# A change to a kernel

A Trainium2 kernel in Tile for eight cores. Each change is traced through the code before it is run; then its result is given, and at the end why.

## The inputs

From the reference program:

~~~python
kernel_name = 'mk_prb_d1_jaxref_r4_dbcecd'
_drawn_inputs = setup_float32
def setup_float32(seed: int=0):
    np.random.seed(seed)
    _w = jnp.asarray
    def _L0_attn_setup():
        import jax, jax.numpy as jnp
        import numpy as np
        B, L, D_IN, D_OUT, H, WIN = (1, 512, 256, 256, 16, 64)
        D_H = D_OUT // H
        key = jax.random.key(0)
        ks = jax.random.split(key, 5)
        s = 0.02
        return {'x': jax.random.normal(ks[0], (B, L, D_IN), dtype=jnp.float32), 'Wq': jax.random.normal(ks[1], (D_IN, D_OUT), dtype=jnp.float32) * s, 'Wk': jax.random.normal(ks[2], (D_IN, D_OUT), dtype=jnp.float32) * s, 'Wv': jax.random.normal(ks[3], (D_IN, D_OUT), dtype=jnp.float32) * s, 'Wo': jax.random.normal(ks[4], (D_OUT, D_IN), dtype=jnp.float32) * s}
    _L0_attn_in = _L0_attn_setup()
    def _L0_ffn_setup():
        import jax, jax.numpy as jnp
        import numpy as np
        EPS = 1e-06
        LN_EPS = 1e-05
        def _absmean_core(W):
            gamma = jnp.mean(jnp.abs(W)) + EPS
            Ws = W / gamma
            Wq = jnp.sign(Ws) * jnp.minimum(jnp.round(jnp.abs(Ws)), 1.0)
            return (Wq, gamma)
        @jax.custom_vjp
        def absmean(W):
            return _absmean_core(W)[0]
        def _absmean_fwd(W):
            Wq, gamma = _absmean_core(W)
            return (Wq, gamma)
        def _absmean_bwd(gamma, g):
            return (g / gamma,)
        absmean.defvjp(_absmean_fwd, _absmean_bwd)
        def layernorm(x, w, b, eps=LN_EPS):
            mu = jnp.mean(x, axis=-1, keepdims=True)
            var = jnp.mean((x - mu) ** 2, axis=-1, keepdims=True)
            return (x - mu) * jax.lax.rsqrt(var + eps) * w + b
        key = jax.random.key(0)
        k1, k2, k3 = jax.random.split(key, 3)
        d, h = (256, 1024)
        B, T = (8, 512)
        return {'x': jax.random.normal(k1, (B, T, d), jnp.float32), 'W_fc': jax.random.normal(k2, (h, d), jnp.float32), 'ln_w': jnp.ones((h,), jnp.float32), 'ln_b': jnp.zeros((h,), jnp.float32), 'W_proj': jax.random.normal(k3, (d, h), jnp.float32)}
    _L0_ffn_in = _L0_ffn_setup()
    _d = {'L0_attn_x': _L0_attn_in['x'], 'L0_attn_Wq': _L0_attn_in['Wq'], 'L0_attn_Wk': _L0_attn_in['Wk'], 'L0_attn_Wv': _L0_attn_in['Wv'], 'L0_attn_Wo': _L0_attn_in['Wo'], 'L0_ffn_W_fc': _L0_ffn_in['W_fc'], 'L0_ffn_ln_w': _L0_ffn_in['ln_w'], 'L0_ffn_ln_b': _L0_ffn_in['ln_b'], 'L0_ffn_W_proj': _L0_ffn_in['W_proj']}
    _x0 = _d['L0_attn_x']
    _d['L0_attn_x'] = jax.random.normal(jax.random.fold_in(jax.random.key(0), 1), (8, 512, 256), dtype=_x0.dtype)
    del _x0
    return _d
def setup_float32(seed=0):
    import zlib
    import numpy as np
    out = dict(_drawn_inputs(seed))
    spreads = {'L0_ffn_ln_w': (1.0, 0.2), 'L0_ffn_ln_b': (0.0, 0.1)}
    factors = {'L0_attn_Wq': 8.0, 'L0_attn_Wk': 8.0, 'L0_attn_Wv': 8.0, 'L0_attn_Wo': 8.0}
    for name, (base, spread) in spreads.items():
        noise = np.random.default_rng([zlib.crc32(name.encode()), seed]).standard_normal(out[name].shape)
        drawn = base * np.exp(spread * noise) if base else spread * noise
        out[name] = jnp.asarray(drawn.astype(out[name].dtype))
    for name, factor in factors.items():
        out[name] = (out[name] * factor).astype(out[name].dtype)
    return out
def setup_inputs():
    return {k: jnp.asarray(v).astype(jnp.bfloat16) for k, v in setup_float32(0).items()}
~~~

## The kernel

This version passes the check below.

~~~python
import concourse.bass as bass
import concourse.tile as tile
from concourse import mybir
from concourse.libnrt import (
    PhysicalAddress,
    get_dma_mask_from_physical,
    logical_to_physical_core_id,
)
FP32 = mybir.dt.float32
BF16 = mybir.dt.bfloat16
ALU = mybir.AluOpType
ACTF = mybir.ActivationFunctionType
ENG = mybir.EngineType
ALL8 = ("core_a", "core_b", "hbm")
CHIP = [list(range(8))]
def input_shard_spec():
    return {
        "L0_attn_x": (ALL8, None, None),
        "L0_ffn_W_fc": (ALL8, None),
        "L0_ffn_W_proj": (None, ALL8),
        "L0_ffn_ln_w": (ALL8,),
        "L0_ffn_ln_b": (ALL8,),
    }
def _root_of(arm):
    r = arm.logical % 8
    return logical_to_physical_core_id(arm.logical - r, arm.node_id_4, trn_type="TRN2")
def kernel(tc, ins, outs):
    nc = tc.nc
    out = outs[0]
    x = ins["L0_attn_x"]
    with (
        tc.sbuf_pool(name="const", bufs=1) as cp,
        tc.sbuf_pool(name="big", bufs=1) as bp,
        tc.sbuf_pool(name="work", bufs=4) as wp,
        tc.psum_pool(name="psc", bufs=2) as psc,
        tc.psum_pool(name="pmm", bufs=2) as pmm,
        tc.psum_pool(name="ppc", bufs=2) as ppc,
        tc.manual_schedule(engines={ENG.PE, ENG.Activation, ENG.DVE, ENG.Pool, ENG.SP}),
    ):
        x_sb = bp.tile([128, 4, 256], BF16, name="x_sb")
        xv = x[0].rearrange("(t p) d -> p t d", p=128)
        wfc = bp.tile([128, 256], BF16, name="wfc")
        wpj = bp.tile([128, 2, 128], BF16, name="wpj")
        W = {n: bp.tile([128, 2, 256], BF16, name=n) for n in ("Wq", "Wk", "Wv", "Wo")}
        lw2 = cp.tile([128, 2], BF16, name="lw2")
        def load_w(e, n):
            e.dma_start(out=W[n][:], in_=ins["L0_attn_" + n][:, :].rearrange("(c p) n -> p c n", p=128))
        nc.sync.dma_start(out=x_sb[:, 0:2], in_=xv[:, 0:2])
        nc.scalar.dma_start(out=x_sb[:, 2:4], in_=xv[:, 2:4])
        nc.sync.dma_start(out=wfc[:], in_=ins["L0_ffn_W_fc"][:, :])
        nc.scalar.dma_start(out=wpj[:], in_=ins["L0_ffn_W_proj"][:, :].rearrange("(c p) h -> p c h", p=128))
        load_w(nc.sync, "Wq")
        load_w(nc.sync, "Wk")
        load_w(nc.sync, "Wv")
        nc.sync.dma_start(out=lw2[:, 0:1], in_=ins["L0_ffn_ln_w"][:].unsqueeze(1))
        nc.sync.dma_start(out=lw2[:, 1:2], in_=ins["L0_ffn_ln_b"][:].unsqueeze(1))
        load_w(nc.sync, "Wo")
        wz = cp.tile([128, 512], BF16, name="wz")
        nc.vector.memset(wz[:], 0.0)
        ones = cp.tile([128, 128], BF16, name="ones")
        nc.vector.memset(ones[:], 1.0)
        zm = cp.tile([128, 64], BF16, name="zm")
        nc.vector.memset(zm[:], -20.0)
        hm_a = cp.tile([128, 2, 4], FP32, name="hm_a")
        nc.vector.memset(hm_a[:], 0.25)
        onesf = cp.tile([128, 128], FP32, name="onesf")
        nc.vector.memset(onesf[:], 1.0)
        eps5 = cp.tile([128, 1], FP32, name="eps5")
        nc.vector.memset(eps5[:], 1e-5)
        xnT = bp.tile([128, 2, 512], BF16, name="xnT")
        kT = bp.tile([128, 2, 576], BF16, name="kT")
        nc.vector.memset(kT[:, :, 0:64], 0.0)
        vt = bp.tile([128, 4, 2, 16, 17], BF16, name="vt")
        nc.vector.memset(vt[:, :, 1, :, 16:17], 1.0)
        nc.vector.memset(vt[0:64, 0, 0], 0.0)
        MW = 520
        mine = bp.tile([128, MW], BF16, name="mine")
        nc.vector.memset(mine[:, 512:MW], 1.0 / 1024)
        inv = cp.tile([128, 1], BF16, name="inv")
        nc.vector.memset(inv[:], 1.0 / 1024)
        tot1 = bp.tile([128, 2], FP32, name="tot1")
        tot8 = bp.tile([128, 8, 2], FP32, name="tot8")
        every = bp.tile([128, 8, MW], BF16, name="every")
        recv = [bp.tile([128, 8, 256], BF16, name=f"recv{t}") for t in range(4)]
        mhalf = cp.tile([128, 4], FP32, name="mhalf")
        nc.gpsimd.memset(mhalf[:], -0.5)
        ident = cp.tile([128, 128], BF16, name="ident")
        nc.gpsimd.affine_select(out=ident[:], in_=ones[:], pattern=[[-1, 128]], compare_op=ALU.is_equal,
                                fill=0.0, base=0, channel_multiplier=1)
        hm_b = cp.tile([128, 2, 4], FP32, name="hm_b")
        nc.gpsimd.affine_select(out=hm_b[:], in_=hm_a[:], pattern=[[-64, 2], [-16, 4]], compare_op=ALU.is_ge,
                                fill=0.0, base=0, channel_multiplier=1)
        hm_c = cp.tile([128, 2, 4], FP32, name="hm_c")
        nc.gpsimd.affine_select(out=hm_c[:], in_=hm_b[:], pattern=[[64, 2], [16, 4]], compare_op=ALU.is_ge,
                                fill=0.0, base=15, channel_multiplier=-1)
        mkT = cp.tile([128, 128], BF16, name="mkT")
        for r in range(2):
            p = slice(64 * r, 64 * r + 64)
            nc.gpsimd.affine_select(out=mkT[p, 0:64], in_=zm[p, :], pattern=[[1, 64]], compare_op=ALU.is_ge,
                                    fill=-1e30, base=-1, channel_multiplier=-1)
            nc.gpsimd.affine_select(out=mkT[p, 64:128], in_=zm[p, :], pattern=[[-1, 64]], compare_op=ALU.is_ge,
                                    fill=-1e30, base=0, channel_multiplier=1)
        with tc.collective(replica_groups=CHIP, shared_outs=[tot8[:], every[:]] + [r_[:, 1:8] for r_ in recv], sems=6) as cc:
            junkp = psc.tile([128, 2, 512], FP32, name="junkp", tag="sc")
            for k in range(8):
                nc.tensor.matmul(junkp[:, k % 2], ones[:], wz[:], start=True, stop=True)
            st = wp.tile([128, 4, 6], FP32, name="st")
            mv = wp.tile([128, 4, 2], FP32, name="mv")
            rs = wp.tile([128, 4], FP32, name="rs")
            ve = wp.tile([128, 4], FP32, name="ve")
            xn = bp.tile([128, 4, 256], BF16, name="xn")
            hm = cp.tile([128, 4], FP32, name="hm")
            id2 = cp.tile([128, 64], BF16, name="id2")
            asum = wp.tile([128, 2], FP32, name="asum")
            junk = wp.tile([128, 256], BF16, name="junk")
            junk2 = wp.tile([128, 256], BF16, name="junk2")
            def bn(t):
                nc.vector.bn_stats(st[:, t], x_sb[:, t])
            def ag(t):
                nc.vector.bn_aggr(mv[:, t], st[:, t])
            def rstd(t):
                nc.vector.tensor_scalar(ve[:, t:t + 1], mv[:, t, 1:2], 1e-5, None, ALU.add)
                nc.gpsimd.tensor_tensor(rs[:, t:t + 1], ve[:, t:t + 1], mhalf[:, 0:1], ALU.pow)
            def xnorm(t):
                nc.vector.tensor_scalar(xn[:, t], x_sb[:, t], mv[:, t, 0:1], rs[:, t:t + 1], ALU.subtract, ALU.mult)
            def xtr(t, pool, tag):
                pxt = pool.tile([128, 2, 128], BF16, name="pxt", tag=tag)
                for c in range(2):
                    nc.tensor.transpose(pxt[:, c], xn[:, t, c * 128:(c + 1) * 128], ident[:])
                return pxt
            def xev(t, pxt):
                if t < 2:
                    nc.scalar.copy(xnT[:, :, 128 * t:128 * t + 128], pxt[:])
                else:
                    nc.vector.tensor_copy(xnT[:, :, 128 * t:128 * t + 128], pxt[:])
            nc.scalar.activation(junk[:], wfc[:], ACTF.Abs, accum_out=asum[:, 0:1])
            nc.scalar.activation(junk2[:], wpj[:].rearrange("p c h -> p (c h)"), ACTF.Abs, accum_out=asum[:, 1:2])
            bn(0)
            bn(1)
            ag(0)
            ag(1)
            rstd(0)
            rstd(1)
            bn(2)
            nc.vector.tensor_tensor(hm[:], hm_c[:, 0], hm_c[:, 1], ALU.add)
            bn(3)
            xnorm(0)
            ag(2)
            ag(3)
            rstd(2)
            xnorm(1)
            rstd(3)
            nc.vector.tensor_tensor(id2[:], ident[:, 0:64], ident[:, 64:128], ALU.add)
            xnorm(2)
            xnorm(3)
            xev(0, xtr(0, pmm, "mm"))
            xev(1, xtr(1, pmm, "mm"))
            ptot = psc.tile([128, 2], FP32, name="ptot", tag="sc")
            nc.tensor.matmul(ptot[:], onesf[:], asum[:], start=True, stop=True)
            nc.vector.tensor_copy(tot1[:], ptot[:])
            inc = cc.remote_dma_broadcast_einops(tot8[:], tot1[:], remote_sem=cc.sems[0], repeat="R p f -> S p R f")
            cc.wait_inc(cc.sems[0], inc, acquire=[tot8[:]])
            qm = bp.tile([128, 2, 8, 4, 64], BF16, name="qm")
            qT = bp.tile([128, 2, 512], BF16, name="qT")
            def proj_mm(w, hf, pool, tag):
                pq = pool.tile([128, 2, 256], FP32, name="p" + w, tag=tag)
                for g in range(2):
                    for c in range(2):
                        nc.tensor.matmul(pq[:, g], W[w][:, c, g * 128:(g + 1) * 128],
                                         xnT[:, c, 256 * hf:256 * hf + 256], start=c == 0, stop=c == 1)
                return pq
            def q_evac(pq, hf):
                nc.scalar.copy(qT[:, :, 256 * hf:256 * hf + 256], pq[:])
            def k_evac(pq, hf):
                nc.scalar.copy(kT[:, :, 64 + 256 * hf:320 + 256 * hf], pq[:])
            def q_mask(hf):
                for i in range(4):
                    nc.vector.tensor_scalar(qm[:, :, 4 * hf:4 * hf + 4, i, :],
                                            qT[:, :, 256 * hf:256 * hf + 256].rearrange("p g (b q) -> p g b q", q=64),
                                            hm[:, i:i + 1], None, ALU.mult)
            def v_mm(hf, pool, tag):
                pv = pool.tile([128, 2, 256], FP32, name="pv", tag=tag)
                for u in range(2):
                    t = 2 * hf + u
                    for c in range(2):
                        nc.tensor.matmul(pv[:, u], xnT[:, c, 128 * t:128 * t + 128], W["Wv"][:, c, :], start=c == 0, stop=c == 1)
                return pv
            def v_evac(pv, hf):
                ts = slice(2 * hf, 2 * hf + 2)
                nc.scalar.copy(vt[:, ts, 1, :, 0:16], pv[:].rearrange("p u (h d) -> p u h d", d=16))
                n = 2 - hf
                nc.sync.dma_start(out=vt[64:128, ts, 0], in_=vt[0:64, ts, 1])
                nc.sync.dma_start(out=vt[0:64, 2 * hf + 1:2 * hf + 1 + n, 0], in_=vt[64:128, 2 * hf:2 * hf + n, 1])
            def scores(n):
                t, g = divmod(n, 2)
                ps = psc.tile([128, 2, 4, 2, 64], FP32, name="ps", tag="sc")
                rows = [slice(0, 64), slice(64, 128)]
                for r in range(2):
                    nc.tensor.matmul(ps[:, r].rearrange("p i b q -> p (i b q)"), mkT[rows[r], :],
                                     id2[rows[r], :].unsqueeze(1).to_broadcast([64, 8, 64]),
                                     start=True, stop=False, tile_position=(64 * r, 0))
                for bb in range(2):
                    b = 2 * t + bb
                    for r in range(2):
                        nc.tensor.matmul(ps[:, r, :, bb, :], kT[rows[r], g, 64 * b:64 * b + 128],
                                         qm[rows[r], g, b], start=False, stop=bb == 1, tile_position=(64 * r, 0))
                return ps
            def expo(ps):
                pr = wp.tile([128, 8, 128], BF16, name="pr")
                nc.scalar.activation(pr[:].rearrange("p h q -> p (h q)"), ps[:].rearrange("p r i b q -> p (r i b q)"), ACTF.Exp)
                return pr
            pcs_ = {}
            def pvmm(n, pr):
                t, g = divmod(n, 2)
                if g == 0:
                    pcs_[t] = ppc.tile([128, 2, 8, 17], FP32, name="pc", tag="pc")
                pc = pcs_[t]
                for h in range(8):
                    for bb in range(2):
                        nc.tensor.matmul(pc[64 * bb:64 * bb + 64, g, h, :], pr[:, h, 64 * bb:64 * bb + 64],
                                         vt[:, t, bb, g * 8 + h, :], start=True, stop=True, tile_position=(0, 64 * bb))
            cxs = {}
            cT = bp.tile([128, 4, 2, 128], BF16, name="cT")
            base = bp.tile([128, 4, 256], FP32, name="base")
            rd = bp.tile([128, 4, 2, 8], FP32, name="rd")
            def norm(t):
                pc = pcs_[t]
                cx = wp.tile([128, 2, 8, 16], BF16, name="cx")
                nc.vector.reciprocal(rd[:, t], pc[:, :, :, 16])
                nc.vector.tensor_tensor(cx[:], pc[:, :, :, 0:16], rd[:, t].unsqueeze(3).to_broadcast([128, 2, 8, 16]), ALU.mult)
                cxs[t] = cx
            def ctr(t):
                pt = pmm.tile([128, 2, 128], BF16, name="pt", tag="mm")
                for g in range(2):
                    nc.tensor.transpose(pt[:, g], cxs[t][:, g].rearrange("p h d -> p (h d)"), ident[:])
                nc.vector.tensor_copy(cT[:, t], pt[:])
            def wo(t):
                po = pmm.tile([128, 256], FP32, name="po", tag="mm")
                for c in range(2):
                    nc.tensor.matmul(po[:], cT[:, t, c], W["Wo"][:, c, :], start=c == 0, stop=c == 1)
                nc.vector.tensor_tensor(base[:, t], po[:], x_sb[:, t], ALU.add)
            pr = {}
            pq0 = proj_mm("Wq", 0, ppc, "pc")
            px2 = xtr(2, pmm, "mm")
            px3 = xtr(3, pmm, "mm")
            pk0 = proj_mm("Wk", 0, ppc, "pc")
            pv0 = v_mm(0, psc, "sc")
            pq1 = None
            xev(2, px2)
            xev(3, px3)
            q_evac(pq0, 0)
            k_evac(pk0, 0)
            v_evac(pv0, 0)
            q_mask(0)
            pq1 = proj_mm("Wq", 1, pmm, "mm")
            pk1 = proj_mm("Wk", 1, pmm, "mm")
            q_evac(pq1, 1)
            q_mask(1)
            ps = scores(0)
            pr[0] = expo(ps)
            k_evac(pk1, 1)
            ps = scores(1)
            pr[1] = expo(ps)
            pv1 = v_mm(1, ppc, "pc")
            v_evac(pv1, 1)
            ps = scores(2)
            pr[2] = expo(ps)
            ps = scores(3)
            pr[3] = expo(ps)
            th = wp.tile([128, 2], FP32, name="th")
            nth = wp.tile([128, 2], FP32, name="nth")
            nc.vector.tensor_reduce(th[:], tot8[:].rearrange("p r f -> p f r"), mybir.AxisListType.X, ALU.add)
            nc.vector.tensor_scalar(nth[:], th[:], -0.5 / 262144.0, -0.5e-6, ALU.mult, ALU.add)
            nc.vector.tensor_scalar(th[:], th[:], 0.5 / 262144.0, 0.5e-6, ALU.mult, ALU.add)
            tern = []
            tbs = []
            ws = (wfc[:], wpj[:].rearrange("p c h -> p (c h)"))
            for i in range(2):
                tb = wp.tile([128, 256], BF16, name="tb")
                nc.vector.tensor_scalar(tb[:], ws[i], nth[:, i:i + 1], None, ALU.is_lt)
                tbs.append(tb)
            for i in range(2):
                tt = bp.tile([128, 256], BF16, name=f"tern{i}")
                nc.vector.scalar_tensor_tensor(tt[:], ws[i], th[:, i:i + 1], tbs[i][:], ALU.is_gt, ALU.subtract)
                tern.append(tt)
            pvmm(0, pr[0])
            pvmm(1, pr[1])
            pw = pmm.tile([128, 4, 128], BF16, name="pw", tag="mm")
            for i in range(2):
                for c in range(2):
                    nc.tensor.transpose(pw[:, 2 * i + c], tern[i][:, c * 128:(c + 1) * 128], ident[:])
            tpT = bp.tile([128, 2, 128], BF16, name="tpT")
            nc.vector.tensor_copy(tpT[:], pw[:, 2:4])
            nc.vector.tensor_copy(mine[:, 0:256], pw[:, 0:2].rearrange("p a b -> p (a b)"))
            nc.vector.tensor_scalar(mine[:, 256:512], tpT[:].rearrange("p a b -> p (a b)"), lw2[:, 0:1], None, ALU.mult)
            norm(0)
            ps = scores(4)
            pr[4] = expo(ps)
            pbp = pmm.tile([128, 2, 2], FP32, name="pbp", tag="mm")
            for c in range(2):
                nc.tensor.matmul(pbp[:, :, c], tpT[:, c], lw2[:], start=True, stop=True)
            nc.vector.tensor_copy(mine[:, 513:517], pbp[:].rearrange("p a c -> p (a c)"))
            nc.vector.tensor_tensor(mine[:, 517:519], pbp[:, 0], mine[:, 513:515], ALU.subtract)
            inc = cc.remote_dma_broadcast_einops(every[:], mine[:], remote_sem=cc.sems[1], repeat="R p f -> S p R f")
            cc.wait_inc(cc.sems[1], inc, acquire=[every[:]])
            ps = scores(5)
            pr[5] = expo(ps)
            ctr(0)
            pvmm(2, pr[2])
            pvmm(3, pr[3])
            norm(1)
            wo(0)
            ps = scores(6)
            pr[6] = expo(ps)
            ps = scores(7)
            pr[7] = expo(ps)
            ctr(1)
            pvmm(4, pr[4])
            pvmm(5, pr[5])
            norm(2)
            wo(1)
            def ffn1(t):
                ph = psc.tile([128, 8, 128], FP32, name="ph", tag="sc")
                for j in range(8):
                    for c in range(2):
                        nc.tensor.matmul(ph[:, j], every[:, j, c * 128:(c + 1) * 128], xnT[:, c, 128 * t:128 * t + 128],
                                         start=c == 0, stop=c == 1)
                return ph
            def gelu(ph):
                gT = wp.tile([128, 8, 128], BF16, name="gT")
                nc.scalar.activation(gT[:].rearrange("p j n -> p (j n)"), ph[:].rearrange("p j n -> p (j n)"), ACTF.Gelu)
                return gT
            def sq(gT):
                g2 = wp.tile([128, 8, 128], BF16, name="g2")
                nc.vector.tensor_tensor(g2[:], gT[:], gT[:], ALU.mult)
                return g2
            bsum = wp.tile([128, 6], FP32, name="bsum")
            csc = wp.tile([128, 2], FP32, name="csc")
            b16 = wp.tile([128, 6], BF16, name="b16")
            pb = pmm.tile([128, 2, 256], FP32, name="pb", tag="mm")
            bc = bp.tile([128, 2, 256], FP32, name="bc")
            gT = {}
            g2 = {}
            ph = ffn1(0)
            gT[0] = gelu(ph)
            nc.vector.tensor_reduce(bsum[:], every[:, :, 513:519].rearrange("p r f -> p f r"), mybir.AxisListType.X, ALU.add)
            nc.vector.tensor_copy(b16[:, 0:2], bsum[:, 2:4])
            nc.vector.scalar_tensor_tensor(csc[:], bsum[:, 0:2], -1.0, bsum[:, 4:6], ALU.mult, ALU.subtract)
            nc.vector.tensor_copy(b16[:, 2:4], csc[:])
            nc.vector.tensor_tensor(b16[:, 4:6], csc[:], b16[:, 2:4], ALU.subtract)
            pvmm(6, pr[6])
            pvmm(7, pr[7])
            ctr(2)
            norm(3)
            for c in range(2):
                nc.tensor.matmul(pb[:, 0, c * 128:(c + 1) * 128], b16[:, c:c + 1].to_broadcast([128, 128]), ident[:],
                                 start=True, stop=True)
            for c in range(2):
                for k in range(2):
                    nc.tensor.matmul(pb[:, 1, c * 128:(c + 1) * 128], b16[:, 2 + 2 * k + c:3 + 2 * k + c].to_broadcast([128, 128]),
                                     ident[:], start=k == 0, stop=k == 1)
            nc.scalar.copy(bc[:], pb[:])
            ph = ffn1(1)
            gT[1] = gelu(ph)
            wo(2)
            ctr(3)
            g2[0] = sq(gT[0])
            base2 = {}
            def addbias(t):
                base2[t] = bp.tile([128, 256], FP32, name=f"base2_{t}")
                nc.gpsimd.tensor_tensor(base2[t][:], base[:, t], bc[:, 0], ALU.add)
            for t in range(3):
                addbias(t)
            def ffn2(gT, g2, first):
                pg = pmm.tile([128, 258], FP32, name="pg", tag="mm")
                if first:
                    for k, g_ in enumerate((gT, g2)):
                        for j in range(8):
                            nc.tensor.matmul(pg[:, 256 + k:257 + k], g_[:, j], inv[:], start=j == 0, stop=j == 7)
                n = 256 if first else 257
                for j in range(8):
                    nc.tensor.matmul(pg[:, 0:n], gT[:, j], every[:, j, 256:256 + n], start=j == 0, stop=j == 7)
                if not first:
                    for j in range(8):
                        nc.tensor.matmul(pg[:, 257:258], g2[:, j], inv[:], start=j == 0, stop=j == 7)
                return pg
            def stats(t, pg):
                m2 = wp.tile([128, 1], FP32, name="m2")
                nc.vector.scalar_tensor_tensor(m2[:], pg[:, 256:257], pg[:, 256:257], eps5[:], ALU.mult, ALU.subtract)
                va = wp.tile([128, 1], FP32, name="va")
                nc.vector.tensor_scalar(va[:], pg[:, 257:258], m2[:], 1e-5, ALU.subtract, ALU.max)
                rr = wp.tile([128, 1], FP32, name="rr")
                nc.gpsimd.tensor_tensor(rr[:], va[:], mhalf[:, 0:1], ALU.pow)
                return rr
            def center(t, pg):
                tm = wp.tile([128, 256], FP32, name="tm")
                nc.vector.scalar_tensor_tensor(tm[:], bc[:, 1], pg[:, 256:257], pg[:, 0:256], ALU.mult, ALU.add)
                return tm
            def fin(t, tm, rr):
                nc.vector.scalar_tensor_tensor(recv[t][:, 0], tm[:], rr[:], base2[t][:], ALU.mult, ALU.add)
            def fin_last(t, pg, rr):
                nr = wp.tile([128, 1], FP32, name="nr")
                nc.vector.tensor_tensor(nr[:], pg[:, 256:257], rr[:], ALU.mult)
                u = wp.tile([128, 256], FP32, name="u")
                nc.vector.scalar_tensor_tensor(u[:], bc[:, 1], nr[:], base2[t][:], ALU.mult, ALU.add)
                nc.vector.scalar_tensor_tensor(recv[t][:, 0], pg[:, 0:256], rr[:], u[:], ALU.mult, ALU.add)
            def send(t):
                sem = cc.sems[2 + t]
                for arm in tc.SwitchCoreId([ENG.Pool, ENG.SP], n=256):
                    r = arm.logical % 8
                    root = _root_of(arm)
                    if r:
                        pa_ = PhysicalAddress.from_phys(root, node_id=arm.node_id_4)
                        mask = get_dma_mask_from_physical(int(arm) % 128, root)
                        cc.remote_dma(recv[t][:, r], recv[t][:, 0], remote_sem=sem, pid=pa_.pnc,
                                      routing_id=pa_.rid, dma_engine_mask=mask)
                    else:
                        tot = 0
                        for k in range(1, 8):
                            ph_ = logical_to_physical_core_id(arm.logical + k, arm.node_id_4, trn_type="TRN2")
                            tot += bin(get_dma_mask_from_physical(ph_, root)).count("1")
                        cc.wait_inc(sem, tot, acquire=[recv[t][:, 1:8]])
                        tok = slice(t * 128, (t + 1) * 128)
                        nc.sync.dma_start(out=out[:, tok, :].rearrange("r p d -> p r d"), in_=recv[t][:])
            pg = {}
            rr = {}
            tm = {}
            pg[0] = ffn2(gT[0], g2[0], False)
            wo(3)
            addbias(3)
            ph = ffn1(2)
            gT[2] = gelu(ph)
            g2[1] = sq(gT[1])
            ph = ffn1(3)
            gT[3] = gelu(ph)
            rr[0] = stats(0, pg[0])
            tm[0] = center(0, pg[0])
            g2[2] = sq(gT[2])
            fin(0, tm[0], rr[0])
            send(0)
            pg[1] = ffn2(gT[1], g2[1], False)
            rr[1] = stats(1, pg[1])
            tm[1] = center(1, pg[1])
            g2[3] = sq(gT[3])
            fin(1, tm[1], rr[1])
            send(1)
            pg[2] = ffn2(gT[2], g2[2], False)
            rr[2] = stats(2, pg[2])
            pg[3] = ffn2(gT[3], g2[3], True)
            rr[3] = stats(3, pg[3])
            tm[2] = center(2, pg[2])
            fin(2, tm[2], rr[2])
            send(2)
            fin_last(3, pg[3], rr[3])
            send(3)
~~~

## The check

Each version is built for the chip and then run in the instruction-level simulator with its race detector on. The run must end, and the outputs must be finite and agree with the reference within bounds. A version can fail by a data race, a semaphore race, a deadlock, NaN or inf, wrong values, a read of memory that it has not written, or a refusal by the build. The simulator fills memory that was never written with NaN and refuses most reads of bytes that still belong to an earlier tile. Tile gives a tile its slot at its first write; tiles of one tag take their slots in the order in which the code first writes them, while other ready work may be reordered; a deadlock over slots is found when the kernel is built.

## Change 1, to the kernel above

~~~diff
--- before.py
+++ after.py
@@ -13,6 +13,7 @@
 ENG = mybir.EngineType
 ALL8 = ("core_a", "core_b", "hbm")
 CHIP = [list(range(8))]
+LO, HI = 1e-30, 1e30
 def input_shard_spec():
     return {
         "L0_attn_x": (ALL8, None, None),
@@ -319,6 +320,56 @@
             pvmm(5, pr[5])
             norm(2)
             wo(1)
+            def guard():
+                rdf = rd[:].rearrange("p t g h -> p (t g h)")
+                cl = wp.tile([128, 64], FP32, name="cl")
+                nc.vector.tensor_scalar(cl[:], rdf, LO, HI, ALU.max, ALU.min)
+                eq = wp.tile([128, 64], FP32, name="eq")
+                cnt = wp.tile([128, 1], FP32, name="cnt")
+                nc.vector.scalar_tensor_tensor(eq[:], cl[:], 1.0, rdf, ALU.mult, ALU.is_equal, accum_out=cnt[:])
+                pf = ppc.tile([128, 1], FP32, name="pf", tag="pc")
+                nc.tensor.matmul(pf[:], onesf[:], cnt[:], start=True, stop=True)
+                flag = wp.tile([128, 1], mybir.dt.int32, name="flag")
+                nc.vector.tensor_copy(flag[:], pf[:])
+                return nc.values_load(flag[0:1, 0:1], engines=[ENG.PE, ENG.DVE, ENG.Pool], min_val=0, max_val=8192)
+            def exact():
+                ebase = wp.tile([128, 1], FP32, name="ebase")
+                nc.gpsimd.memset(ebase[:], 2.718281828459045)
+                rows = [slice(0, 64), slice(64, 128)]
+                for t in range(4):
+                    for g in range(2):
+                        ps = psc.tile([128, 2, 4, 128], FP32, name="pse", tag="sc")
+                        for r in range(2):
+                            for bb in range(2):
+                                b = 2 * t + bb
+                                o = ps[64 * bb:64 * bb + 64, r]
+                                nc.tensor.matmul(o, id2[rows[r], :], mkT[rows[r], :].unsqueeze(1).to_broadcast([64, 4, 128]),
+                                                 start=True, stop=False, tile_position=(64 * r, 64 * bb))
+                                for i in range(4):
+                                    nc.tensor.matmul(ps[64 * bb:64 * bb + 64, r, i], qm[rows[r], g, b, i],
+                                                     kT[rows[r], g, 64 * b:64 * b + 128], start=False, stop=i == 3,
+                                                     tile_position=(64 * r, 64 * bb))
+                        se = wp.tile([128, 8, 128], FP32, name="se")
+                        nc.vector.tensor_copy(se[:], ps[:].rearrange("p r i k -> p (r i) k"))
+                        if t == 0:
+                            nc.vector.memset(se[0:64, :, 0:64], -1e30)
+                        mx = wp.tile([128, 8], FP32, name="mx")
+                        nc.vector.tensor_reduce(mx[:], se[:], mybir.AxisListType.X, ALU.max)
+                        nc.vector.tensor_tensor(se[:], se[:], mx[:].unsqueeze(2).to_broadcast([128, 8, 128]), ALU.subtract)
+                        nc.vector.tensor_scalar(se[:], se[:], -87.0, None, ALU.max)
+                        ee = wp.tile([128, 8, 128], BF16, name="ee")
+                        nc.gpsimd.tensor_tensor(ee[:].rearrange("p h k -> p (h k)"), ebase[:].to_broadcast([128, 1024]),
+                                                se[:].rearrange("p h k -> p (h k)"), ALU.pow)
+                        pe = pmm.tile([128, 8, 128], BF16, name="pe", tag="mm")
+                        for h in range(8):
+                            nc.tensor.transpose(pe[:, h], ee[:, h], ident[:])
+                        pre = wp.tile([128, 8, 128], BF16, name="pr")
+                        nc.vector.tensor_copy(pre[:], pe[:])
+                        pvmm(2 * t + g, pre)
+                    norm(t)
+                    ctr(t)
+                    wo(t)
+                    nc.gpsimd.tensor_tensor(base2[t][:], base[:, t], bc[:, 0], ALU.add)
             def ffn1(t):
                 ph = psc.tile([128, 8, 128], FP32, name="ph", tag="sc")
                 for j in range(8):
@@ -433,6 +484,9 @@
             g2[1] = sq(gT[1])
             ph = ffn1(3)
             gT[3] = gelu(ph)
+            good = guard()
+            with tc.If(good != 8192):
+                exact()
             rr[0] = stats(0, pg[0])
             tm[0] = center(0, pg[0])
             g2[2] = sq(gT[2])
~~~

### Trace

**Step 1. The hunks.**
- Hunk 1 adds the Python constants `LO, HI = 1e-30, 1e30`.
- Hunk 2 adds `guard()`. It uses new `wp` tags `cl`, `eq`, `cnt`, `flag`, a PSUM tile `pf` under tag `pc`, and a register load on PE, DVE and Pool.
- Hunk 2 also adds `exact()`. It uses new `wp` tags `ebase`, `se`, `mx`, `ee`, the shared name `pr`, PSUM tags `sc` (`pse`), `mm` (`pe`, `pt`, `po`) and `pc`, and rewrites `rd`, `cT`, `base`, `base2`.
- Hunk 3 calls `guard()` after `gelu(ph)` of tile 3, and calls `exact()` under `tc.If(good != 8192)`, before `stats(0, pg[0])`.

**Step 2. Is `rd` complete when the guard reads it?** `rd` is [128, 4, 2, 8], 64 floats per partition. `norm(t)` writes `rd[:, t]`; `norm(0)` to `norm(3)` all stand earlier on the vector queue, the last after `ctr(2)`. All 64 columns have a writer. The read is a DVE read after a DVE write, and Tile adds the semaphore.

**Step 3. What is the count?** `cl` is `rdf` clamped to [1e-30, 1e30], and `eq` is 1.0 where `cl` equals `rdf`. `accum_out` is expected to give 64 per partition. `matmul(pf[:], onesf[:], cnt[:])` sums 128 partitions: 128 × 64 = 8192, exact in fp32 and equal to the constant. Operands are both fp32, as in the `ptot` matmul. `pf` goes through VectorE to an int32 SBUF tile, a legal PSUM read.

Could `rd` leave the range? The scaled weights have spread 0.16 and `xn` has unit variance over 256 inputs, so q and k have spread near 2.6. A score over 16 dims times 0.25 has spread near 6.5. The shift is -20. A query with a single key at score -25 gives exp(-45), near 3e-20, and `rd` near 3e19. Reaching 1e30 needs a score near -49, over seven spreads. The count is therefore expected to be 8192 and the branch not taken. Were the accumulator semantics different, `exact()` would run, so its contents matter too.

**Step 4. Slots of `pf`.** Tag `pc` has 2 one-bank slots. The latest holders are `pcs_[2]` and `pcs_[3]`, last read by `norm(2)` and `norm(3)`, both earlier in DVE order. `pf` therefore obtains a slot without waiting for a later line.

**Step 5. Does the guard form a cycle between queues?** PE reaches the `pf` matmul after `ffn1(3)`, which needs an `sc` slot freed by `gelu` of tile 1 on ScalarE. Ahead of that `gelu`, ScalarE waits for `ffn1` results and, at its copy to `bc`, for the `pb` matmuls, which stand earlier. DVE reaches `cl` after `sq(gT[1])`, then waits for PE at `flag`. PE, DVE and Pool then load `flag`. Nothing PE does before `pf` needs a DVE line after the guard: `ffn2(gT[0], g2[0])` uses the earlier `sq(gT[0])`. Pool has `addbias(3)` last before it. The waits run in one direction.

**Step 6. Slots of `mm` across the branch.** `pg[0]` is first written before the If and read after it by `stats` and `center`, so it holds one of two slots. `wo(3)` took the other and released it at its DVE add. Inside, `pe`, `pt` and `po` come in sequence: 4 × (2 `pe` + 1 `pt` + 1 `po`) = 16 tiles. Would strict rotation put `pe` on the slot of `pg[0]` and stall for ever? Tile allocates a slot at first write from the free ones, so `pe` takes the slot freed by `po`. `pe` frees after `tensor_copy(pre[:], pe[:])`, `pt` after the copy to `cT`, `po` after the add to `base`; one slot suffices for the chain. It closes, though with no slack.

**Step 7. PSUM sizes and row tiles.** `pse` is 2×4×128×4 = 4096 B, two banks, equal to `ph`. `pe` is 8×128×2 = 2048 B, one bank. The total stays 4 + 2 + 2 = 8 banks. In `pse`, bank r is written only with row tile 64r, so two row tiles never meet in one bank. The two bb halves are column tiles 0 and 64, on different quadrants. The Trainium skill says `first_mm` clears bits per bank and written quadrants; each (r, bb) start covers its own 64 partitions and full 512 columns, and the four `start=False` matmuls then add. No group clears another's bits.

**Step 8. Values in `exact()`.** `id2[rows[r]]` as stationary and `mkT` as moving give out[q, k] = mkT[q, k], the transpose of the mask in `scores`. `qm[rows[r], g, b, i]` is [64, 64] and `kT[..., 64*b:64*b+128]` is [64, 128], so out is [64 q, 128 k]. For t=0, bb=0, keys 0 to 63 are padding and are set to -1e30. Row maxima are subtracted, clamped at -87, and raised as e^x; exp(-87) is about 1.6e-38, finite. The transposes give `pe[k, h, bb*64+q]` with h = 4r + i, the layout `pvmm` takes. The softmax is shift-invariant, so `norm`, `ctr`, `wo` and `base2` recover the same quantities. Last trip t=3, g=1 reads `kT` columns 448 to 575, inside 576.

**Step 9. Engines and operands.** Pool touches `ebase`, `se`, `ee`, `base`, `bc`, `base2`, all SBUF; none is PSUM. Each two-input DVE operation starts both at partition 0. The branch has only PE, DVE and Pool instructions, matching `engines=[ENG.PE, ENG.DVE, ENG.Pool]`; no ScalarE or DMA instruction lies inside. `base2[3]` exists because `addbias(3)` precedes the If.

**Step 10. Order with later readers.** `fin(0, ...)` reads `base2[0]` on DVE, possibly written by Pool in the branch. Tile tracks that dependence. `SwitchCoreId` already puts control flow in this collective, though not on PE or DVE. How `tc.If` interacts with the manual schedule and skipped semaphore increments is not visible in the printed lines.

**Step 11. Space.** `se` adds 4 × 4096 B, `ee` 4 × 2048 B, `cl` and `eq` 2 KiB together: about 26 KiB beside roughly 110 KiB, far below 208 KiB.

**Step 12. Weighing.** No printed line yields a fault. The riskiest new access is `pe` under tag `mm` while `pg[0]` is live, closed by allocation from free slots after `wo(3)`'s add. The remaining doubt is builder handling of the conditional. A pass is forecast, with the fallback skipped on these inputs.

Verdict before the run: it passes the check (chance of passing: 77 in 100).

### Result

The version deadlocked.

~~~text
concourse.bass_interp.DeadlockException: Deadlock detected!
Tile pe_755 (needed by I-722, BassTileConditionalBlock from kernel.py::488) is waiting for a slot of tag 'mm' of pool 'pmm' (bufs=2); only 1 of that tag's slots is held (by pg_638), but this control-flow block can't start until as many are free as its body uses.
If the tiles on a line above must be live at the same time, raise bufs= for their tag or give some of them another tag.
Core 0, ins I-1228, InstTensorScalarPtr from kernel.py::440 deadlocked waiting for instruction I-722, BassTileConditionalBlock from kernel.py::488 to start in instruction I-1228
Core 0, ins I-1230, InstTensorScalarPtr from kernel.py::442 deadlocked waiting for instruction I-1228, InstTensorScalarPtr from kernel.py::440 to complete in instruction I-1230
Core 0, ins I-1232, InstTensorTensor from kernel.py::444 deadlocked waiting for instruction I-1230, InstTensorScalarPtr from kernel.py::442 to complete in instruction I-1232
Core 0, ins I-1232, InstTensorTensor from kernel.py::444 deadlocked waiting for instruction I-722, BassTileConditionalBlock from kernel.py::488 to start in instruction I-1232
Core 0, ins I-1234, InstTensorScalarPtr from kernel.py::448 deadlocked waiting for instruction I-1230, InstTensorScalarPtr from kernel.py::442 to start in instruction I-1234
Core 0, ins I-1234, InstTensorScalarPtr from kernel.py::448 deadlocked waiting for instruction I-1228, InstTensorScalarPtr from kernel.py::440 to start in instruction I-1234
Core 0, ins I-1236, InstTensorTensor from kernel.py::386 deadlocked waiting for instruction I-1234, InstTensorScalarPtr from kernel.py::448 to start in instruction I-1236
Core 0, ins I-1237, InstTensorScalarPtr from kernel.py::451 deadlocked waiting for instruction I-1234, InstTensorScalarPtr from kernel.py::448 to complete in instruction I-1237
[cut]
~~~

## Trying a fix

The message says that `pe_755`, needed by the conditional block I-722, waits for a slot of tag `mm` (bufs=2): only one is held, by `pg_638`, but the block cannot start until as many are free as its body uses. The body of `exact()` writes `pe`, `pt` and `po` under `mm` in turn and uses both slots. `pg_638` is `pg[0]`, written by `ffn2` before `with tc.If(good != 8192):`. Its readers, `stats` (I-1228, line 440) and `center` (I-1234, line 448), stand behind the If and wait for I-722 to start, so the slot is never released. The inserted If set this off. The list is cut. A repair must end the use of `pg[0]` before the If; neither reader needs anything the branch rewrites, and PSUM has no bank for a third slot.

~~~diff
--- before.py
+++ after.py
@@ -485,9 +485,9 @@
             ph = ffn1(3)
             gT[3] = gelu(ph)
+            rr[0] = stats(0, pg[0])
+            tm[0] = center(0, pg[0])
             good = guard()
             with tc.If(good != 8192):
                 exact()
-            rr[0] = stats(0, pg[0])
-            tm[0] = center(0, pg[0])
             g2[2] = sq(gT[2])
             fin(0, tm[0], rr[0])
~~~

With both readers of `pg[0]` ahead of the guard, both `mm` slots are free at the If. The `sc` slots are released by `gelu`, the `pc` slots by `norm(3)` and the copy to `flag`. `rr[0]` and `tm[0]` stay live across the branch, under tags its body does not use, and `fin(0)` still follows it. No tile is added, so space is unchanged. What the deadlock may have hidden is the conditional's handling on three engines, or the accumulator's count; a pass is likelier than not. Chance of passing: 77 in 100.

The patched version passed the check.

The pass confirms that ending the use of `pg[0]` before the `If` cures the fault; the patched version was not run on a chip. It does not show that `exact()` computes right values. One correction: `center` (I-1234) does not "wait for I-722 to start" directly; its printed waits are for I-1228 and I-1230. Nor is it true that a repair "must" end the use of `pg[0]` before the If: the message also offers another tag for some of the tiles.

## Why change 1 failed

The deciding rule comes from the message: a control-flow block cannot start until as many slots of a tag are free as its body uses. With one of two held, the demand must be both, though no number for it is printed. Before the change no block stood there: each tile of the tag took a slot at its own first write, and `stats` and `center` had no block to wait for.

On a chip. The build stops while the instructions are being ordered, so no program exists and nothing reaches a chip.

The trace in hindsight. Step 6 went wrong. It reached the right pair, `pe` against a live `pg[0]`, and closed it with "one slot suffices for the chain". It assumed that the body's tiles claim slots one by one as in straight-line code. The demand is taken for the whole block at its start. Apart from that rule, the printed code showed what was needed: `bufs=2`, 16 body tiles of tag `mm`, and both readers of `pg[0]` after the `If` under a `tc.manual_schedule` that lists DVE.

Step 5 concluded "The waits run in one direction" from the guard alone, never taking the block itself as a waiter on slots. Step 10 left the conditional as not visible, although Tile schedules an `If` as one discrete unit that cannot interleave with outside instructions; `stats` could not slip in between the body's allocations. Step 12 repeated the error by naming allocation from free slots as what closes the risk. The bank count of step 7 and the roughly 26 KiB of step 11 hold. The pass of the patched version does not print the count of step 3 or show whether the branch was taken.

To carry over. When a change puts a `tc.If` body into a Tile kernel, compare the slots its body uses of each tag with those that can be free when the block starts. A tile written before the block, not used in its body, and last read by an instruction that must wait for the block keeps its slot until then, so a body that uses all of that tag's slots for its own tiles can never start.
